# Rescheduling the scalar engine's gated-output copies in the mixer, earlier activation loads in the first expert stage, and a denser combine schedule in the last stage

A Trainium2 kernel in raw Bass, reviewed for correctness before it was run.

## The reference

~~~python
import numpy as np
import jax
import jax.numpy as jnp
def _softmax(x, axis=-1):
    return jax.nn.softmax(x, axis=axis)
def _gelu(x):
    return jax.nn.gelu(x, approximate=True)
def _silu(x):
    return jax.nn.silu(x)
def _sigmoid(x):
    return jax.nn.sigmoid(x)
def _layernorm(x, axis=-1, eps=1e-05):
    m = jnp.mean(x, axis=axis, keepdims=True)
    v = jnp.var(x, axis=axis, keepdims=True)
    return (x - m) / jnp.sqrt(v + eps)
def _scatter_add(tgt, idx, src, axis=0):
    return tgt.at[idx].add(src)
def _segment_sum(src, seg, n):
    return jax.ops.segment_sum(src, seg, n)
kernel_name = 'mk_macaron_d1_jaxref_r8_90f061'
def setup_inputs(seed: int=0):
    np.random.seed(seed)
    _w = jnp.asarray
    def _L0_attn_setup():
        import jax, jax.numpy as jnp
        import numpy as np
        D_MODEL = 128
        EXPAND = 2
        HEADDIM = 64
        D_STATE = 128
        D_CONV = 4
        D_INNER = EXPAND * D_MODEL
        NHEADS = D_INNER // HEADDIM
        CONV_DIM = D_INNER + 2 * D_STATE
        EPS = 1e-05
        def _causal_depthwise_conv(u, w, b):
            B, L, C = u.shape
            up = jnp.pad(u, ((0, 0), (D_CONV - 1, 0), (0, 0)))
            y = b
            for k in range(D_CONV):
                y = y + up[:, k:k + L, :] * w[:, k]
            return y
        def _rms(v):
            return v * jax.lax.rsqrt(jnp.mean(v * v, axis=-1, keepdims=True) + EPS)
        key = jax.random.key(seed)
        ks = jax.random.split(key, 8)
        d_in_proj = 2 * D_INNER + 2 * D_STATE + NHEADS
        x = jax.random.normal(ks[0], (2, 256, D_MODEL), jnp.float32)
        W_in = jax.random.normal(ks[1], (D_MODEL, d_in_proj), jnp.float32) * D_MODEL ** (-0.5)
        conv_w = jax.random.normal(ks[2], (CONV_DIM, D_CONV), jnp.float32) * 0.2
        conv_b = jnp.zeros((CONV_DIM,), jnp.float32)
        dt = jnp.exp(jax.random.uniform(ks[3], (NHEADS,), jnp.float32, minval=np.log(0.001), maxval=np.log(0.1)))
        dt_bias = dt + jnp.log(-jnp.expm1(-dt))
        A_log = jnp.log(jax.random.uniform(ks[4], (NHEADS,), jnp.float32, minval=1.0, maxval=16.0))
        D = jnp.ones((NHEADS,), jnp.float32)
        norm_w = jnp.ones((D_INNER,), jnp.float32)
        W_out = jax.random.normal(ks[5], (D_INNER, D_MODEL), jnp.float32) * D_INNER ** (-0.5)
        return dict(x=x, W_in=W_in, conv_w=conv_w, conv_b=conv_b, dt_bias=dt_bias, A_log=A_log, D=D, norm_w=norm_w, W_out=W_out)
    _L0_attn_in = _L0_attn_setup()
    def _L0_ffn_setup():
        import jax, jax.numpy as jnp
        import numpy as np
        TOP_K = 2
        key = jax.random.key(seed)
        k0, k1, k2, k3, k4 = jax.random.split(key, 5)
        B, S, D, H, E = (4, 256, 128, 256, 8)
        x = jax.random.normal(k0, (B, S, D), dtype=jnp.float32)
        router_w = jax.random.normal(k1, (E, D), dtype=jnp.float32) * D ** (-0.5)
        w_gate = jax.random.normal(k2, (E, D, H), dtype=jnp.float32) * D ** (-0.5)
        w_up = jax.random.normal(k3, (E, D, H), dtype=jnp.float32) * D ** (-0.5)
        w_down = jax.random.normal(k4, (E, H, D), dtype=jnp.float32) * H ** (-0.5)
        return {'x': x, 'router_w': router_w, 'w_gate': w_gate, 'w_up': w_up, 'w_down': w_down}
    _L0_ffn_in = _L0_ffn_setup()
    _d = {'L0_attn_x': _L0_attn_in['x'], 'L0_attn_W_in': _L0_attn_in['W_in'], 'L0_attn_conv_w': _L0_attn_in['conv_w'], 'L0_attn_conv_b': _L0_attn_in['conv_b'], 'L0_attn_dt_bias': _L0_attn_in['dt_bias'], 'L0_attn_A_log': _L0_attn_in['A_log'], 'L0_attn_D': _L0_attn_in['D'], 'L0_attn_norm_w': _L0_attn_in['norm_w'], 'L0_attn_W_out': _L0_attn_in['W_out'], 'L0_ffn_router_w': _L0_ffn_in['router_w'], 'L0_ffn_w_gate': _L0_ffn_in['w_gate'], 'L0_ffn_w_up': _L0_ffn_in['w_up'], 'L0_ffn_w_down': _L0_ffn_in['w_down']}
    _x0 = _d['L0_attn_x']
    _d['L0_attn_x'] = jax.random.normal(jax.random.fold_in(jax.random.key(seed), 1), (8, 1024, 128), dtype=_x0.dtype)
    del _x0
    return _d
def reference(L0_attn_x, L0_attn_W_in, L0_attn_conv_w, L0_attn_conv_b, L0_attn_dt_bias, L0_attn_A_log, L0_attn_D, L0_attn_norm_w, L0_attn_W_out, L0_ffn_router_w, L0_ffn_w_gate, L0_ffn_w_up, L0_ffn_w_down):
    def _L0_attn_ref(x, W_in, conv_w, conv_b, dt_bias, A_log, D, norm_w, W_out):
        import jax, jax.numpy as jnp
        import numpy as np
        D_MODEL = 128
        EXPAND = 2
        HEADDIM = 64
        D_STATE = 128
        D_CONV = 4
        D_INNER = EXPAND * D_MODEL
        NHEADS = D_INNER // HEADDIM
        CONV_DIM = D_INNER + 2 * D_STATE
        EPS = 1e-05
        def _causal_depthwise_conv(u, w, b):
            B, L, C = u.shape
            up = jnp.pad(u, ((0, 0), (D_CONV - 1, 0), (0, 0)))
            y = b
            for k in range(D_CONV):
                y = y + up[:, k:k + L, :] * w[:, k]
            return y
        def _rms(v):
            return v * jax.lax.rsqrt(jnp.mean(v * v, axis=-1, keepdims=True) + EPS)
        b, l, _ = x.shape
        zxbcdt = x @ W_in
        z = zxbcdt[..., :D_INNER]
        xBC = zxbcdt[..., D_INNER:D_INNER + CONV_DIM]
        dt = jax.nn.softplus(zxbcdt[..., -NHEADS:] + dt_bias)
        xBC = jax.nn.silu(_causal_depthwise_conv(xBC, conv_w, conv_b))
        xs = xBC[..., :D_INNER].reshape(b, l, NHEADS, HEADDIM)
        Bm = xBC[..., D_INNER:D_INNER + D_STATE]
        Cm = xBC[..., D_INNER + D_STATE:]
        A = -jnp.exp(A_log)
        decay = jnp.exp(dt * A)
        def step(h, inp):
            dec_t, dt_t, x_t, B_t, C_t = inp
            h = h * dec_t[:, :, None, None] + (dt_t[:, :, None] * x_t)[..., None] * B_t[:, None, None, :]
            y_t = jnp.einsum('bhpn,bn->bhp', h, C_t)
            return (h, y_t)
        h0 = jnp.zeros((b, NHEADS, HEADDIM, D_STATE), x.dtype)
        xs_t = (decay.transpose(1, 0, 2), dt.transpose(1, 0, 2), xs.transpose(1, 0, 2, 3), Bm.transpose(1, 0, 2), Cm.transpose(1, 0, 2))
        _, ys = jax.lax.scan(step, h0, xs_t)
        y = ys.transpose(1, 0, 2, 3) + D[None, None, :, None] * xs
        y = y.reshape(b, l, D_INNER)
        y = _rms(y * jax.nn.silu(z)) * norm_w
        out = y @ W_out
        return _rms(out) + x
    def _L0_ffn_ref(x, router_w, w_gate, w_up, w_down):
        import jax, jax.numpy as jnp
        import numpy as np
        TOP_K = 2
        B, S, D = x.shape
        E = router_w.shape[0]
        xt = x.reshape(-1, D)
        logits = xt @ router_w.T
        topk_vals, topk_idx = jax.lax.top_k(logits, TOP_K)
        g = jax.nn.sigmoid(topk_vals)
        g = g / (g.sum(axis=-1, keepdims=True) + 1e-10)
        out = jnp.zeros_like(xt)
        for e in range(E):
            ge = jnp.sum(jnp.where(topk_idx == e, g, jnp.zeros_like(g)), axis=-1)
            h = jax.nn.silu(xt @ w_gate[e]) * (xt @ w_up[e])
            out = out + ge[:, None] * (h @ w_down[e])
        return out.reshape(B, S, D)
    x = L0_attn_x
    x = x + 0.5 * _L0_ffn_ref(_layernorm(x, axis=-1), L0_ffn_router_w, L0_ffn_w_gate, L0_ffn_w_up, L0_ffn_w_down)
    x = x + _L0_attn_ref(_layernorm(x, axis=-1), L0_attn_W_in, L0_attn_conv_w, L0_attn_conv_b, L0_attn_dt_bias, L0_attn_A_log, L0_attn_D, L0_attn_norm_w, L0_attn_W_out)
    x = x + 0.5 * _L0_ffn_ref(_layernorm(x, axis=-1), L0_ffn_router_w, L0_ffn_w_gate, L0_ffn_w_up, L0_ffn_w_down)
    return x
_drawn_inputs = setup_inputs
def setup_inputs(seed=0):
    import zlib
    import numpy as np
    out = dict(_drawn_inputs(seed))
    spreads = {'L0_attn_conv_b': (0.0, 0.1), 'L0_attn_D': (1.0, 0.2), 'L0_attn_norm_w': (1.0, 0.2)}
    factors = {'L0_attn_A_log': 52.552}
    for name, (base, spread) in spreads.items():
        noise = np.random.default_rng([zlib.crc32(name.encode()), seed]).standard_normal(out[name].shape)
        drawn = base * np.exp(spread * noise) if base else spread * noise
        out[name] = jnp.asarray(drawn.astype(out[name].dtype))
    for name, factor in factors.items():
        out[name] = (out[name] * factor).astype(out[name].dtype)
    return out
~~~

## The kernel before

This version passed the check below.

Parts that the change does not touch are left out, as marked.

~~~python
import concourse.bass as bass
from concourse import mybir
from contextlib import ExitStack
P = 128
D = 128
BATCH, SEQ = 8, 1024
N = BATCH * SEQ
TILES = N // P
E = 8
H = 256
WROW = 4 * H + 4 * D
DOWN = 4 * H
LN_EPS = 1e-5
INNER = 2 * D
HEADS, HD = 4, 64
STATE = 128
CONV = INNER + 2 * STATE
CH = CONV // P
CONV_K = 4
ZW = INNER + HEADS
CT = SEQ // P
FLOOR = -110.0
SPARE = E // 2
XB = 4
# ... lines 25 to 28 left out
ALU = mybir.AluOpType
ACT = mybir.ActivationFunctionType
AX = mybir.AxisListType
ds = bass.ds
class Group:
    def __init__(self, index, first, tiles, pair, x_home, y_home):
        self.index, self.first, self.tiles, self.pair = index, first, tiles, pair
        self.x_home, self.y_home = x_home, y_home
# ... lines 37 to 45 left out
X_HOMES = (16, 20, 16, 24)
Y_HOMES = (8, 16, 16, 16, 24)
# ... lines 48 to 50 left out
MOST = max(Y_HOMES)
SOON = 2 * SEQ // P
# ... lines 53 to 64 left out
def build(nc, io, out):
    ctx = ExitStack()
    with ctx:
        def sb(name, shape, dt=fp32):
            return ctx.enter_context(nc.sbuf_tensor(name, shape, dt))
        def sem(name):
            return ctx.enter_context(nc.semaphore(name))
        b_x = ctx.enter_context(nc.psum_tensor("bank0", [P, 512], fp32))
        b_r = ctx.enter_context(nc.psum_tensor("bank1", [P, 512], fp32))
        b_gu = [ctx.enter_context(nc.psum_tensor(f"banks{2 + 2 * i}", [P, 1024], fp32)) for i in range(2)]
        b_h = ctx.enter_context(nc.psum_tensor("bank6", [P, 512], fp32))
        b_dn = ctx.enter_context(nc.psum_tensor("bank7", [P, 512], fp32))
# ... lines 77 to 99 left out
        SIDE = CH * SEQ + CT * ZW
        shared = sb("shared", [P, 2 * SIDE], f32r)
        w_res = shared[:, 0:E * WROW].rearrange("p (e f) -> p e f", e=E)
        w_dram = nc.dram_tensor("w_split", (E * P, WROW), fp32, kind="Internal").ap()
        xd_dram = [nc.dram_tensor(f"x_dispatched{h}", ((2 * (n + SPARE) - 1) * P, D), fp32, kind="Internal").ap()
                   for h, n in enumerate(X_HOMES)]
        yd_dram = [nc.dram_tensor(f"y_dispatched{h}", ((2 * (n + SPARE) - 1) * P, D), fp32, kind="Internal").ap()
# ... lines 107 to 117 left out
        class Norms:
# ... lines 119 to 152 left out
            def act(self, act, b, h, rstd=None, shift=None):
# ... lines 154 to 158 left out
                last.then_inc(self.s_done, 1)
            def plus(self, act, b, h, more=None, shift=None):
                more = self.more[:] if more is None else more
                shift = self.shift[:] if shift is None else shift
# ... lines 163 to 192 left out
        class MixerWeights:
            STEPS = CONV_K + 2
# ... lines 195 to 229 left out
            def clamp_a(self, dve):
                dve.wait_ge(self.s_a_in, 16)
                nc.vector.tensor_scalar(neg_a[:], neg_a[:], 88.0, None, ALU.min).then_inc(self.s_al, 1)
            def exp_a(self, act):
                act.wait_ge(self.s_al, 1)
# ... lines 235 to 238 left out
        class Setup:
            FILLS = [(0, 0, 23), (1, 0, 23), (2, 0, 31), (0, 23, 39), (1, 23, 47), (3, 0, 55), (2, 31, 39)]
            def __init__(self):
# ... lines 242 to 249 left out
                self.s_fill = [sem(f"filled{n}") for n in range(len(self.FILLS))]
            def load_x(self, sp, b):
                sp.dma_start(x_sb[:, CT * b:CT * b + CT, :],
                             io["x"][b * SEQ:(b + 1) * SEQ, :].rearrange("(t p) d -> p t d", p=P)).then_inc(self.s_x[b], 16)
            def load_raw(self, sp, e):
                raw = w_res[:, e, :].bitcast(fp32)
# ... lines 256 to 353 left out
        class Router:
# ... lines 355 to 473 left out
            def select(self, dve, c, g):
                n = g.tiles
                need(dve, self.s_cnt, g.index)
                nc.vector.tensor_tensor(self.selb[:, 0:n, :], self.sel[:, 0, 0:n, :], self.sel[:, 1, 0:n, :], ALU.add
                                        ).then_inc(self.s_selb, 1)
                dve.wait_ge(self.s_selb, g.index + 1)
                c(nc.vector.tensor_reduce(self.base[:], self.selb[:, 0:n, :].rearrange("p t e -> p e t"), AX.X, ALU.add))
                nc.vector.tensor_copy(self.tsum[:], self.base[:]).then_inc(self.s_ts, 1)
            def counts(self, pe, g, ps, ps_total):
                n = g.tiles
                pe.wait_ge(self.s_selb, g.index + 1)
                need(pe, self.s_cread, g.index)
                s = self.selb
                pe.matmul(ps, before_bf[:], s[:, 0:n, :].rearrange("p t e -> p (t e)"), start=True, stop=False)
                for j in range(n - 1):
                    pe.matmul(ps[:, (j + 1) * E:].rearrange("p (t e) -> p t e", e=E), ones_bf[:],
                              bc(s[:, j:j + 1, :], [P, n - 1 - j, E]), start=False, stop=(j == n - 2))
                pe.wait_ge(self.s_ts, g.index + 1)
                pe.matmul(ps_total, ones_bf[:], self.tsum[:], start=True, stop=True).then_inc(self.s_cnt, 1)
            def needs(self, dve, c, g, ps_total):
                n = g.tiles
                dve.wait_ge(self.s_ts, g.index + 1)
                dve.wait_ge(self.s_cnt, g.index + 1)
                c(nc.vector.tensor_copy(self.count[:], ps_total))
                ns = [P, E, n]
# ... lines 499 to 502 left out
            def bases(self, dve, c, g, ps):
# ... lines 504 to 508 left out
                nc.vector.tensor_tensor(at, ps.rearrange("p (j e) -> p j e", e=E), bc(self.base[:].unsqueeze(1), full), ALU.add
                                        ).then_inc(self.s_cread, 1)
                dve.wait_ge(self.s_cread, g.index + 1)
            def rows(self, dve, c, g, k):
                n = g.tiles
# ... lines 514 to 530 left out
            def sigmoid(self, act, groups):
                tiles = slice(groups[0].first, groups[-1].end)
                act.wait_ge(self.s_selb, groups[-1].index + 1)
                nc.scalar.activation(gate[:, :, tiles], self.best[:, :, tiles], ACT.Sigmoid).then_inc(self.s_gt, 1)
            def gates(self, dve, c, groups, made):
# ... lines 536 to 544 left out
            def scatter(self, pool, g, t, apart=False):
                if t == g.first:
                    pool.wait_ge(self.s_row, g.index + 1)
                for k in range(2):
                    sent = self.s_sent[2 * (t % 2) + k]
# ... lines 550 to 562 left out
        class Experts:
# ... lines 564 to 612 left out
            def registers(self, pe, i):
                g = self.group[i]
                if (i - g.pair) % 4 == 0:
                    pe.wait_ge(self.router.s_tab, g.index + 1)
                    last = min(i + 4, g.pair_end)
                    values = nc.values_load_multi_w_load_instructions(
# ... lines 619 to 673 left out
            def hidden_high(self, act, i):
# ... lines 675 to 677 left out
                nc.scalar.activation(self.hh[i % 2][:, 0:n, :], b_h[:, 0:n * P].rearrange("p (u f) -> p u f", f=P), ACT.Copy
                                     ).then_inc(self.s_hh, 1)
            def x_high(self, act, i):
                act.wait_ge(self.s_tr, i + 1)
                need(act, self.s_gu, i - 2)
# ... lines 683 to 785 left out
        def mixer(tmp, r, s_w2, setup, first_rows, kept, stored, gates1):
            def tb(name, shape, dt=fp32):
                return tmp.enter_context(nc.sbuf_tensor(name, shape, dt))
# ... lines 789 to 855 left out
            B = BATCH
            groups = [(k, h) for h in range(2) for k in range(CH)]
            CONVS = [[(1, 3)], [(1, 4)], [(1, 5)], [(1, 6)], [(1, 7)], [], [(2, 0), (2, 1)], [(2, 2)]]
            EARLY = (2, 0)
            ZSTEPS = CT // 2
            ROUTED = BATCH - 1
            STATS, NORM, TURN, LOGITS, CHOOSE, COUNTS, ROWS, TABLE = (6, 7), 10, 11, 13, 14, 15, 16, 20
            LAST_OF = {g.end // CT - 1: g for g in LAYER2}
            GROUP_OF = [g for g in LAYER2 for _ in range(g.tiles // CT)]
            KS = CT // 2
            SEND = [CT * g.end // CT + COUNTS + 1 for g in LAYER2[0:2]]
            FREE = TILES - 2 * CT + 5
# ... lines 868 to 877 left out
            AHEAD = 2 * CT + 6
            with nc.Block(no_gpsimd_drain=True) as block:
# ... lines 880 to 918 left out
                def _(pe):
# ... lines 920 to 1002 left out
                    def turn_y(t):
                        pe.wait_ge(s_y, t + 1)
                        if t < FREE:
                            pe.wait_ge(s_st, t + 1)
                        else:
                            pe.wait_ge(s_ce, 8 * B)
                            pe.wait_ge(s_yc, t - 1)
# ... lines 1010 to 1030 left out
                    for t in range(TILES):
                        b, c = divmod(t, CT)
                        more = b + 1 < B
                        if t + 1 < TILES:
                            front(t + 1)
                        if c == 5 and b + 2 < B:
                            turn(b + 2)
                        convs = [(b + ahead, g) for ahead, g in CONVS[c] if b + ahead < B and (ahead, g) != EARLY]
                        if convs:
                            conv(*convs[0], 0, 1)
                        if t > FREE:
                            mid(t)
                            count(t)
                        if t >= 1:
                            turn_y(t - 1)
                        if more and c < ZSTEPS:
                            zdt(b + 1, 2 * c)
                        for n, (seq, g) in enumerate(convs):
                            conv(seq, g, 2 if n == 0 else 0)
                        if t >= 1:
                            project(t - 1)
                        if t <= FREE:
                            count(t)
                            mid(t)
                        if more and c < ZSTEPS:
                            zdt(b + 1, 2 * c + 1)
                        for q in range(ROUTED):
                            if since(t, q, LOGITS) == 0:
# ... lines 1059 to 1061 left out
                                g_read[0] = (r.s_lread, q + 1)
                        if c == 5 and b + 2 < B:
                            conv(b + 2, EARLY[1])
                        for q in range(ROUTED):
# ... lines 1066 to 1074 left out
                def _(act):
                    def x_high(b):
                        for h in range(2):
                            act.wait_ge(s_z, CT * b)
# ... lines 1079 to 1111 left out
                        i = t % 2
                        b, c = divmod(t, CT)
                        act.wait_ge(s_tk, t + 1)
                        if t >= 2:
                            act.wait_ge(s_mid, t - 1)
                            act.wait_ge(s_xd, t - 1)
                        n = INNER + STATE
                        nc.scalar.activation(tok[i][:, 0:n], b_tok[:, 0:n], ACT.Copy).then_inc(s_tc, 1)
                        if c == 0:
                            if b >= 2:
                                act.wait_ge(s_y, CT * (b - 1))
                            nc.scalar.activation(exs[b % 2][:].rearrange("p k c h -> p (k c h)"),
                                                 b_tok[:, n:n + 2 * CT * HEADS], ACT.Exp)
                        act.wait_ge(s_sg, t + 1)
                        nc.scalar.activation(seg[i][:].rearrange("p h i -> p (h i)"), b_seg[:], ACT.Exp).then_inc(s_eg, 1)
                    def y_copy(t):
                        act.wait_ge(s_yt, t + 1)
                        if t >= 1:
                            act.wait_ge(s_o, t)
                        nc.scalar.activation(yT[:], turned_y(t), ACT.Copy).then_inc(s_yc, 1)
                        if t % CT == 0 and t >= 2 * CT:
                            act.wait_ge(s_x2, t // CT - 1)
                        if t >= 1:
                            act.wait_ge(s_q1, t)
                        nc.scalar.activation(junk[:], y[t % 2][:].rearrange("p h d -> p (h d)"), ACT.Square,
                                             accum_out=ssq[t // CT % 2][:, t % CT:t % CT + 1]).then_inc(s_q1, 1)
                    def out_copy(t):
                        b, c = divmod(t, CT)
                        act.wait_ge(s_o, t + 1)
                        nc.scalar.activation(ob[b % 2][:, c, :], b_z[:, 0:D], ACT.Copy)
                        if t >= 1:
                            act.wait_ge(s_q2, t)
                        nc.scalar.activation(junk2[:], b_z[:, 0:D], ACT.Square,
                                             accum_out=ssq2[b % 2][:, c:c + 1]).then_inc(s_q2, 1)
                    gates1.sigmoid(act, fetched_later)
                    for g in range(8):
                        conv_copy(0, g)
                        z_copy(0, g)
                        if g in (2, 3):
                            norms.plus(act, 0, g - 2)
                        if g in (4, 5):
                            act.wait_ge(norms.s_factors, 2)
                            norms.act(act, 1, g - 4)
                    x_high(1)
                    dt_exp(0)
                    silus(0)
                    mask(0)
                    mask(1)
                    conv_copy(1, 0)
                    conv_copy(1, 1)
                    front(0)
                    for h in range(2):
                        norms.plus(act, 1, h)
                    conv_copy(1, 2)
                    for t in range(TILES):
                        b, c = divmod(t, CT)
                        more = b + 1 < B
                        if t + 1 < TILES:
                            front(t + 1)
                        if c == 5:
                            y_copy(t - 1)
                            if b + 2 < B:
                                x_high(b + 2)
                        if t + 2 < TILES:
                            mask(t + 2)
                        if t >= 1 and c != 5:
                            y_copy(t - 1)
                        if more and c < ZSTEPS:
                            z_copy(b + 1, 2 * c)
                        for ahead, g in CONVS[c]:
                            if b + ahead < B:
                                conv_copy(b + ahead, g)
                        if more and c == 5:
                            silus(b + 1)
                        if t >= 1:
                            out_copy(t - 1)
                        if more and c < ZSTEPS:
                            z_copy(b + 1, 2 * c + 1)
                        for q in range(ROUTED):
                            h = since(t, q, TURN)
                            if h in (0, 1):
# ... lines 1193 to 1196 left out
                            if half in (0, 1):
                                act.wait_ge(s_fac, q + 3)
                                for n in (2 * half, 2 * half + 1):
                                    r.normed(act, KS * q + n, CT * q, rstd3[:, 2 * CT:], shift2[:, CT:])
                        if more and c == 4:
                            dt_exp(b + 1)
                        if b + 2 < B and c in (3, 4):
                            act.wait_ge(s_fac, b + 1)
                            norms.act(act, b + 2, c - 3, rstd3[:, CT:2 * CT], shift2[:, 0:CT])
                        if b + 2 < B and c in (6, 7):
                            norms.plus(act, b + 2, c - 6, rstd_one[:], shift2[:, 0:CT])
                    y_copy(TILES - 1)
                    out_copy(TILES - 1)
                @block.vector
                def _(dve):
                    ch = Chain(dve, norms.s_chain, norms.chained)
                    rc = Chain(dve, r.s_ch)
                    def residual(t):
                        if t >= SOON:
                            combine.dve(dve, t)
                            combine.wait_done(dve, t + 1)
                        norms.stats(ch, t)
                    def x_low(b):
                        for h in range(2):
                            turned.low(dve, b, h, b_acc[h][:])
                    def dt_raw(b):
# ... lines 1223 to 1226 left out
                        ch(nc.vector.tensor_scalar(e3[:], d[:], -1.0, None, ALU.mult))
                        nc.vector.tensor_tensor(e1[:], d[:], e3[:], ALU.max).then_inc(s_d0, 1)
                    def dt_end(b):
                        d = dt[b % 2]
# ... lines 1231 to 1238 left out
                        ch(nc.vector.scalar_tensor_tensor(out=e3[:], in0=e3[:], scalar=2.0, in1=e2[:], op0=ALU.add, op1=ALU.mult))
                        ch(nc.vector.scalar_tensor_tensor(out=d[:], in0=d[:], scalar=0.0, in1=e3[:], op0=ALU.max, op1=ALU.add))
                        ch(nc.vector.tensor_tensor(da[b % 2][:], d[:], bc(neg_a[:].unsqueeze(1), [P, CT, HEADS]), ALU.mult))
                        nc.vector.tensor_scalar(da[b % 2][:], da[b % 2][:], FLOOR, None, ALU.max).then_inc(s_da, 1)
                        dve.wait_ge(s_da, b + 1)
                    def mix(t):
# ... lines 1245 to 1262 left out
                    def after_mid(t):
# ... lines 1264 to 1271 left out
                        if c:
                            nc.vector.tensor_tensor(state[:], stmp[:], up, ALU.add).then_inc(s_st, 1)
                        else:
                            nc.vector.tensor_copy(state[:], up).then_inc(s_st, 1)
                        if t >= 2:
# ... lines 1277 to 1279 left out
                        if c:
                            ch(nc.vector.tensor_tensor(y[i][:], yo, bc(exs[b % 2][:, 0, c, :].unsqueeze(2), hd), ALU.mult))
                            ch(nc.vector.tensor_tensor(y[i][:], y[i][:], xsd[i][:], ALU.add))
                            nc.vector.tensor_tensor(y[i][:], y[i][:], yd, ALU.add).then_inc(s_yd, 1)
                        else:
                            nc.vector.tensor_tensor(y[i][:], xsd[i][:], yd, ALU.add).then_inc(s_yd, 1)
                        dve.wait_ge(s_yd, t + 1)
# ... lines 1287 to 1384 left out
        R_LG, R_TOT = 2 * P, 2 * P + MOST * E
# ... lines 1386 to 1392 left out
        CLOSE = (0, 0, 1, 1, 1, 2, 2, 2, 3, 3, 4)
        EVEN = (0, 0, 1, 1, 2, 3, 3, 3, 4, 5, 5)
        WIDE = (0, 1, 2, 2, 3, 4, 4, 5, 6, 7, 8)
        AHEAD_OF_PAIRS = (0, 0, 1, 1, 2, 3, 3, 3, 4, 4, 5)
# ... lines 1397 to 1435 left out
        class Beside(Placing):
            def __init__(self, r, g, part, part_first, taken, start, stages, norm_first=None):
                self.part, self.start = part, start
                self.norm_first = part_first if norm_first is None else norm_first
                self.k0 = part_first // 2
                self.nk = g.end // 2 - self.k0
                super().__init__(r, g, part_first, taken, start + self.nk, stages)
            def pe(self, pe, i):
# ... lines 1444 to 1446 left out
                if k == 0:
                    need(pe, self.r.s_lread, self.taken)
                    need(pe, self.r.s_cread, self.g.index)
                if 0 <= k < self.nk:
                    self.r.turn(pe, self.k0 + k, b_rx, 1)
# ... lines 1452 to 1458 left out
        def first_stage(tmp, mixer_weights, setup):
            def tb(name, shape, dt=fp32):
                return tmp.enter_context(nc.sbuf_tensor(f"f1_{name}", shape, dt))
            r = Router("r1", tb, LAYER1, gate)
            combine = Combine(tb, 0, LAYER1)
            early = LAYER1[2]
            warm = tb("warm", [P, 1])
            fetched_here = [g for g in LAYER1 if g.first < SOON]
            beside = [Placing(r, early, early.first, early.index, -3, AHEAD_OF_PAIRS)]
            for g, start, stages in zip(LAYER1[3:], (4, 17), (EVEN, WIDE)):
                beside.append(Beside(r, g, g.index, g.first, g.index, start, stages))
            ex = Experts("e1", tb, LAYER1, r, beside[-1].bases_read + 1)
            WEIGHTS = 38
            BACK = PAIRS1 - SOON - 12
            def released(g):
                return LAYER1[g.index - 3].pair_end if g.index >= 3 else -1
            LOADS = 26
            STATS = range(3, 3 + 7)
            MOMENTS = {1: (0, 1, 2), 2: (10, 11, 14)}
            LAG = 8
# ... lines 1479 to 1484 left out
            def first_counts_at(g):
                bank = first_banks[g.index]
                return bank[:, 0:g.tiles * E], bank[:, R_TOT:R_TOT + E]
            def granules(g):
                return range(g.first // 2, g.end // 2)
            with nc.Block(no_gpsimd_drain=True) as block:
                @block.sync
                def _(sp):
                    setup.load_x(sp, 0)
                    sp.dma_start(rw_sb[:], io["router_wT"]).then_inc(setup.s_rw, 16)
                    setup.load_x(sp, 1)
                    setup.fill(sp, 0)
                    setup.load_x(sp, 2)
                    setup.load_x(sp, 3)
                    for e in range(E):
                        setup.load_raw(sp, e)
                    setup.fill(sp, 1)
                    setup.load_x(sp, 4)
                    setup.load_x(sp, 5)
                    sp.wait_ge(setup.s_split, 3)
                    setup.fill(sp, 2)
                    for i in range(PAIRS1 + LAG):
                        if i < PAIRS1:
                            ex.load(sp, i)
                        if i in (8, 10):
                            setup.load_x(sp, 6 if i == 8 else 7)
                        if i >= LAG:
                            ex.store(sp, i - LAG)
                    sp.wait_ge(setup.s_wst, 16 * E)
                @block.gpsimd
                def _(pool):
                    setup.pool(pool)
                    for g in LAYER1:
                        setup.wait_filled(pool, g.index)
                        for t in range(g.first, g.end):
                            r.scatter_paced(pool, ex, g, t, released(g))
                    for t in range(SOON):
                        if t in (g.first for g in LAYER1):
                            ex.wait_stored(pool, group_with(t).pair_end)
                        pool.wait_ge(ex.s_gu, BACK + t + 1)
                        combine.pool(pool, t, True)
                    turned.pad(pool)
                @block.tensor
                def _(pe):
                    pe.wait_ge(setup.s_const, 1)
                    pe.wait_ge(setup.s_rw, 16)
                    for g in LAYER1[0:2]:
                        for k in granules(g):
                            r.turn(pe, k, prologue_bank(k), 4)
                            if k > g.first // 2:
                                r.logits(pe, k - 1, logits_at(g, k - 1), g.index)
                        r.logits(pe, g.end // 2 - 1, logits_at(g, g.end // 2 - 1), g.index)
                        r.counts(pe, g, *first_counts_at(g))
                    for k in granules(early):
                        r.turn(pe, k, prologue_bank(k), 4)
                        if k > early.first // 2:
                            r.logits(pe, k - 1, logits_at(early, k - 1), early.index)
                    r.logits(pe, early.end // 2 - 1, logits_at(early, early.end // 2 - 1), early.index)
                    for i in range(-3, PAIRS1 + 2):
                        if i == 0:
# ... lines 1545 to 1554 left out
                def _(act):
                    def normalise(g):
                        for k in granules(g):
                            r.norm(act, k, g.index, g.first)
                            if k > g.first // 2:
                                r.xT_copy(act, k - 1, prologue_bank(k - 1))
# ... lines 1561 to 1570 left out
                    for i in range(-3, PAIRS1 + 2):
# ... lines 1572 to 1574 left out
                        if i in (6, 10):
                            setup.fill(act, 3 if i == 6 else 4)
                        if i >= 6 and i % 8 == 6 and i // 8 < E:
                            setup.store(act, i // 8)
                        if i == PAIRS1 - 1:
# ... lines 1580 to 1588 left out
                def _(dve):
                    c = Chain(dve, r.s_ch)
                    ln_chain = Chain(dve, norms.s_chain)
                    def loaded(g):
                        for b in range(g.first // CT, (g.end + CT - 1) // CT):
                            dve.wait_ge(setup.s_x[b], 16)
                    def choose(g):
                        r.take(dve, g.first, g.tiles, g.first, b_r[:, R_LG:R_LG + g.tiles * E], g.index)
                        for k in range(2):
                            r.choose(dve, c, g, k)
# ... lines 1599 to 1606 left out
                    for g in LAYER1[0:2]:
                        loaded(g)
                        r.stats(dve, c, range(g.first, g.end), g.first)
                        r.moments(dve, c, g.first, g.tiles)
                    dve.wait_ge(setup.s_const, 1)
                    choose(LAYER1[0])
                    place(LAYER1[0])
                    loaded(LAYER1[2])
                    r.stats(dve, c, range(LAYER1[2].first, LAYER1[2].end), LAYER1[2].first)
                    r.moments(dve, c, LAYER1[2].first, LAYER1[2].tiles)
                    choose(LAYER1[1])
                    place(LAYER1[1])
                    mixer_weights.clamp_a(dve)
                    for e in range(E):
                        setup.low(dve, e)
                    for i in range(-3, PAIRS1 + 2):
                        ex.dve_step(dve, i)
                        for s in beside:
                            s.dve(dve, c, i)
                        if i == -3:
                            loaded(LAYER1[3])
                            r.stats(dve, c, range(LAYER1[3].first, LAYER1[3].end), LAYER1[3].first)
                        if i in STATS:
                            g = LAYER1[4]
                            if i == STATS[0]:
                                loaded(g)
                            at = g.first + 3 * (i - STATS[0])
                            r.stats(dve, c, range(at, min(at + 3, g.end)), g.first)
                        for n in (1, 2):
                            g = LAYER1[2 + n]
                            s = slice(0, g.tiles)
                            if i == MOMENTS[n][0]:
                                r.aggregate(c, s)
                            if i == MOMENTS[n][1]:
                                r.first_guess(dve, c, g.first, s)
                            if i == MOMENTS[n][2]:
                                r.refined(dve, c, s)
                        if i == -3:
                            mixer_weights.negate_a(dve, c)
                        if i == 51:
                            r.gates(dve, c, fetched_here, 1)
                        if i == WEIGHTS:
                            mixer_weights.start(dve)
                        if i >= WEIGHTS and i % 2 == 0 and (i - WEIGHTS) // 2 < mixer_weights.STEPS:
                            mixer_weights.dve(dve, (i - WEIGHTS) // 2)
                        if i >= PAIRS1:
                            turned.low(dve, 0, i - PAIRS1, first_bank[i - PAIRS1])
                        t = i - BACK - 4
                        if 0 <= t < SOON:
                            combine.dve(dve, t)
                        if 1 <= t <= CT:
                            combine.wait_done(dve, t)
                            norms.stats(ln_chain, t - 1)
                        if t == CT + 1:
# ... lines 1661 to 1667 left out
        def last_stage(tmp, r, s_w2, setup, first_rows, last_rows):
            combine = Combine(lambda name, shape, dt=fp32: tmp.enter_context(nc.sbuf_tensor(f"f2_{name}", shape, dt)), 1, LAYER2)
            s_out = sem("out_stored")
            last = LAYER2[3]
            beside = [Beside(r, LAYER2[2], 0, CT * (BATCH - 2), BATCH - 2, -1, CLOSE),
                      Beside(r, last, 1, last.first, BATCH - 1, 7, WIDE, CT * (BATCH - 2))]
            ex = Experts("e2", lambda name, shape, dt=fp32: tmp.enter_context(nc.sbuf_tensor(f"e2_{name}", shape, dt)),
                         LAYER2, r, beside[1].bases_read + 1, first_rows)
            ex.s_w = s_w2
            SIGMOID = beside[1].known
            GATES = SIGMOID + 1
            LAG = 8
            SETTLED = 3
            LANDING = 3
            FIRST_SENT = beside[0].rows_known
            ALL_SENT = FIRST_SENT + TILES - LAYER2[2].first
            FETCH = []
            for g in LAYER2:
                for t in range(g.first, g.end):
                    FETCH.append(max(g.pair_end + SETTLED, FETCH[-1] + 1 if FETCH else ALL_SENT))
            with nc.Block(no_gpsimd_drain=True) as block:
                @block.sync
                def _(sp):
                    def store_out(t):
                        combine.wait_done(sp, t + 2)
                        sp.dma_start(out[t * P:(t + 2) * P, :].rearrange("(t p) d -> p t d", p=P),
                                     x_sb[:, t:t + 2, :]).then_inc(s_out, 16)
                    stored = 0
                    for i in range(PAIRS2 + LAG):
                        if i < PAIRS2:
                            ex.load(sp, i)
                        if i >= LAG:
                            ex.store(sp, i - LAG)
                        while stored < TILES and FETCH[stored + 1] + LANDING + LAG < i:
                            store_out(stored)
                            stored += 2
                    for t in range(stored, TILES, 2):
                        store_out(t)
                    sp.wait_ge(s_out, 16 * TILES // 2)
                @block.gpsimd
                def _(pool):
                    setup.wait_filled(pool, 6)
                    for g in LAYER2[2:]:
                        for t in range(g.first, g.end):
                            r.scatter_paced(pool, ex, g, t, FIRST_SENT + t - LAYER2[2].first)
                    for g in LAYER2:
                        ex.wait_stored(pool, g.pair_end)
                        for t in range(g.first, g.end):
                            if FETCH[t] < PAIRS2:
                                pool.wait_ge(ex.s_gu, FETCH[t] + 1)
                            combine.pool(pool, t, FETCH[t] < PAIRS2)
                @block.tensor
                def _(pe):
                    for i in range(-2, PAIRS2 + 2):
                        if i == 0:
                            pe.wait_ge(ex.s_w, 16 * E)
                        ex.pe_step(pe, i)
                        for s in beside:
                            s.pe(pe, i)
                @block.scalar
                def _(act):
                    for i in range(-2, PAIRS2 + 2):
                        ex.act_step(act, i)
                        for s in beside:
                            s.act(act, i)
                        if i == SIGMOID:
                            r.sigmoid(act, LAYER2)
                @block.vector
                def _(dve):
                    c = Chain(dve, r.s_ch, r.chained)
                    for i in range(-2, PAIRS2 + 2):
                        ex.dve_step(dve, i)
                        if i == -2:
                            last_rows.factors(dve, Chain(dve, norms.s_chain, norms.chained), r)
                        if i == -1:
                            last_rows.finish(dve, r)
                        for s in beside:
                            s.dve(dve, c, i)
                        if i in (0, 1):
                            at = last.first + 4 * i
                            r.stats(dve, c, range(at, at + 4), CT * (BATCH - 2))
                        if i == 2:
                            r.moments(dve, c, CT * (BATCH - 2), CT, CT)
                        if i == GATES:
                            r.gates(dve, c, LAYER2, 1)
                        if i - LANDING in FETCH:
                            combine.dve(dve, FETCH.index(i - LANDING))
                    for t in range(TILES):
                        if FETCH[t] + LANDING > PAIRS2 + 1:
                            combine.dve(dve, t)
        setup = Setup()
        with ExitStack() as tmp:
            mixer_weights = MixerWeights(lambda name, shape, dt=fp32: tmp.enter_context(nc.sbuf_tensor(name, shape, dt)))
            stored, gates1 = first_stage(tmp, mixer_weights, setup)
        with ExitStack() as tmp:
            r2 = Router("r2", lambda name, shape, dt=fp32: tmp.enter_context(nc.sbuf_tensor(f"r2_{name}", shape, dt)), LAYER2)
            s_w2 = sem("e2_weights_loaded")
            def kept(name, shape, dt=fp32):
                return tmp.enter_context(nc.sbuf_tensor(f"kept_{name}", shape, dt))
            first_rows = FirstRows(kept, LAYER2[0])
            last_rows = LastRows(kept)
            with ExitStack() as inner:
                mixer(inner, r2, s_w2, setup, first_rows, last_rows, stored, gates1)
            last_stage(tmp, r2, s_w2, setup, first_rows, last_rows)
_INS = ['x', 'router_wT', 'w_gate', 'w_up', 'w_down', 'W_in', 'conv_wT', 'conv_bT', 'dt_bias', 'A_log', 'D', 'norm_wT', 'W_out']
def kernel(**inputs):
# ... lines 1774 to 1784 left out
    for name in _INS:
        a = np.ascontiguousarray(given[name])
        arrays[f"in_{name}_dram"] = a
        io[name] = nc.dram_tensor(f"in_{name}_dram", a.shape, mybir.dt.from_np(a.dtype), kind="ExternalInput").ap()
    out = nc.dram_tensor("out_dram", (N, D), fp32, kind="ExternalOutput").ap()
# ... lines 1790 to 1793 left out
~~~

## The change

The change shortens waits at three points. In the mixer, the scalar engine's `y_copy` is split into `yT_copy` and `y_squares`, so that near the end of a sequence the transposed output reaches TensorE before the next tile's front work, and in the tail after `FREE` the whole copy precedes the mask. In the first stage the last two `x` loads are issued sooner, and VectorE waits only for the sequence that each statistics step reads. In the last stage, gathers are paced at five steps per six tiles, and VectorE may combine several tiles in one step.

~~~diff
--- before.py
+++ after.py
@@ -1123,19 +1123,23 @@
                             nc.scalar.activation(exs[b % 2][:].rearrange("p k c h -> p (k c h)"),
                                                  b_tok[:, n:n + 2 * CT * HEADS], ACT.Exp)
                         act.wait_ge(s_sg, t + 1)
                         nc.scalar.activation(seg[i][:].rearrange("p h i -> p (h i)"), b_seg[:], ACT.Exp).then_inc(s_eg, 1)
-                    def y_copy(t):
+                    def yT_copy(t):
                         act.wait_ge(s_yt, t + 1)
                         if t >= 1:
                             act.wait_ge(s_o, t)
                         nc.scalar.activation(yT[:], turned_y(t), ACT.Copy).then_inc(s_yc, 1)
+                    def y_squares(t):
                         if t % CT == 0 and t >= 2 * CT:
                             act.wait_ge(s_x2, t // CT - 1)
                         if t >= 1:
                             act.wait_ge(s_q1, t)
                         nc.scalar.activation(junk[:], y[t % 2][:].rearrange("p h d -> p (h d)"), ACT.Square,
                                              accum_out=ssq[t // CT % 2][:, t % CT:t % CT + 1]).then_inc(s_q1, 1)
+                    def y_copy(t):
+                        yT_copy(t)
+                        y_squares(t)
                     def out_copy(t):
                         b, c = divmod(t, CT)
                         act.wait_ge(s_o, t + 1)
                         nc.scalar.activation(ob[b % 2][:, c, :], b_z[:, 0:D], ACT.Copy)
@@ -1165,17 +1169,21 @@
                     conv_copy(1, 2)
                     for t in range(TILES):
                         b, c = divmod(t, CT)
                         more = b + 1 < B
+                        if more and c == 6:
+                            yT_copy(t - 1)
                         if t + 1 < TILES:
                             front(t + 1)
-                        if c == 5:
+                        if c == 5 or t > FREE:
                             y_copy(t - 1)
-                            if b + 2 < B:
-                                x_high(b + 2)
+                        if c == 5 and b + 2 < B:
+                            x_high(b + 2)
                         if t + 2 < TILES:
                             mask(t + 2)
-                        if t >= 1 and c != 5:
+                        if more and c == 6:
+                            y_squares(t - 1)
+                        elif t >= 1 and c != 5 and t <= FREE:
                             y_copy(t - 1)
                         if more and c < ZSTEPS:
                             z_copy(b + 1, 2 * c)
                         for ahead, g in CONVS[c]:
@@ -1505,10 +1513,10 @@
                     setup.fill(sp, 2)
                     for i in range(PAIRS1 + LAG):
                         if i < PAIRS1:
                             ex.load(sp, i)
-                        if i in (8, 10):
-                            setup.load_x(sp, 6 if i == 8 else 7)
+                        if i in (3, 5):
+                            setup.load_x(sp, 6 if i == 3 else 7)
                         if i >= LAG:
                             ex.store(sp, i - LAG)
                     sp.wait_ge(setup.s_wst, 16 * E)
                 @block.gpsimd
@@ -1627,11 +1635,10 @@
                             loaded(LAYER1[3])
                             r.stats(dve, c, range(LAYER1[3].first, LAYER1[3].end), LAYER1[3].first)
                         if i in STATS:
                             g = LAYER1[4]
-                            if i == STATS[0]:
-                                loaded(g)
                             at = g.first + 3 * (i - STATS[0])
+                            dve.wait_ge(setup.s_x[min(at + 2, TILES - 1) // CT], 16)
                             r.stats(dve, c, range(at, min(at + 3, g.end)), g.first)
                         for n in (1, 2):
                             g = LAYER1[2 + n]
                             s = slice(0, g.tiles)
@@ -1683,9 +1690,9 @@
             ALL_SENT = FIRST_SENT + TILES - LAYER2[2].first
             FETCH = []
             for g in LAYER2:
                 for t in range(g.first, g.end):
-                    FETCH.append(max(g.pair_end + SETTLED, FETCH[-1] + 1 if FETCH else ALL_SENT))
+                    FETCH.append(max(g.pair_end + SETTLED, ALL_SENT + 1 + t * 5 // 6))
             with nc.Block(no_gpsimd_drain=True) as block:
                 @block.sync
                 def _(sp):
                     def store_out(t):
@@ -1714,9 +1721,9 @@
                         ex.wait_stored(pool, g.pair_end)
                         for t in range(g.first, g.end):
                             if FETCH[t] < PAIRS2:
                                 pool.wait_ge(ex.s_gu, FETCH[t] + 1)
-                            combine.pool(pool, t, FETCH[t] < PAIRS2)
+                            combine.pool(pool, t)
                 @block.tensor
                 def _(pe):
                     for i in range(-2, PAIRS2 + 2):
                         if i == 0:
@@ -1749,10 +1756,11 @@
                         if i == 2:
                             r.moments(dve, c, CT * (BATCH - 2), CT, CT)
                         if i == GATES:
                             r.gates(dve, c, LAYER2, 1)
-                        if i - LANDING in FETCH:
-                            combine.dve(dve, FETCH.index(i - LANDING))
+                        for t in range(TILES):
+                            if i - LANDING == FETCH[t]:
+                                combine.dve(dve, t)
                     for t in range(TILES):
                         if FETCH[t] + LANDING > PAIRS2 + 1:
                             combine.dve(dve, t)
         setup = Setup()
~~~

## The check

The check is the build for the chip, then a run in the instruction-level simulator with its race detector on. The run must end, and the outputs must be finite and agree with the reference within bounds. The ways it can end:

A. it passes
B. a data race: two accesses to the same memory (SBUF, PSUM or DRAM) that nothing orders, a PSUM bank conflict among them
C. a semaphore race: a wait that different increments can meet, or an increment or clear that is not ordered with a wait and can change what the wait sees
D. deadlock or hang: instructions wait on each other for ever, whether the build finds the cycle, the simulator stops, or the run times out
E. NaN or inf turns up in an output or on the way
F. wrong values: finite, but they differ from the reference by more than the check allows
G. a read of memory that was never written or still holds another tile's data, or an access out of bounds
H. the build refuses the kernel: no space, an operand or instruction that the hardware rules do not allow, or a check of the builder such as low-precision accumulation
I. the chip stops the program with an error

## The review, before the run

**Mixer, scalar engine: which branches run on each trip.** The constants are `TILES = 64`, `CT = 8`, `B = 8`, `FREE = 64 - 16 + 5 = 53`. The first new branch, `if more and c == 6: yT_copy(t - 1)`, runs at t = 6, 14, 22, 30, 38, 46 and 54. At t = 54, b is 6 and `more` is `7 < 8`, which is true. The second branch, `if c == 5 or t > FREE: y_copy(t - 1)`, runs at c = 5 and at t = 54 to 63. The two sets meet at t = 54.

On that trip the engine issues `yT_copy(53)`, `front(55)`, `y_copy(53)` (both halves), `mask(56)`, and then `y_squares(53)` under `if more and c == 6`. Tile 53 is therefore copied twice and squared twice. The `elif ... t <= FREE` does not exclude this case, because the `c == 6` arm is tested first.

**`yT` and `s_yc`.** `yT` is a single buffer. ACT writes it, and the PE reads it in `project`. The guard against overwriting it is `act.wait_ge(s_o, t)`, which means that the previous tile's projection is done.

The second `yT_copy(53)` waits only for `s_yt >= 54` and `s_o >= 53`. Both already hold, so nothing places it after `project(53)`, which reads the first copy. The waits of `front(55)` between the two copies (`s_tk`, `s_mid`, `s_xd`, `s_sg`) appear to come from PE and GpSimd work issued before that projection. The second write also has no completion wait on the first write.

The count is then one too high: `s_yc` is 55 after tile 53, where it should be 54. The body of `project` is not shown, but its natural wait is `s_yc >= t + 1`. `project(54)` would then pass on the duplicate and read `yT` while or before `yT_copy(54)` writes it. Every later projection would be one copy early, so the values would be wrong too. `turn_y` also waits on this semaphore (`s_yc, t - 1`) and is released one copy early.

**`junk`, `ssq`, `s_q1`.** Each Square waits for `s_q1 >= t` before reusing `junk`, so the author orders writes even within one engine. Both Squares of tile 53 wait for 53. The second is not ordered behind the first on `junk` or on the `ssq` column. `s_q1` is also one ahead afterwards.

**Other c = 6 trips.** At t = 6 to 46, `yT_copy(t-1)` and `y_squares(t-1)` each run once. `yT_copy` before `front(t+1)` needs PE `turn_y(t-1)`. That follows PE `front(t+1)`, which should need ACT's `front(t)` and `mask(t+1)`, both from the previous ACT trip. No cycle is visible. In the tail, `y_copy` before `mask(t+2)` needs nothing from that mask.

**First stage.** `load_x(6)` and `load_x(7)` move earlier on SP and add no wait. The statistics steps take three tiles and wait for the sequence of the last one. Sequences are eight tiles long, so an earlier step or `loaded(LAYER1[3])` covers the lower sequence when a step straddles two. This is safe.

**Last stage.** `FETCH` stays non-decreasing and may repeat. The new loop over `t` serves repeats, where `FETCH.index` would have found only the first. The remainder loop covers exactly `FETCH[t] + LANDING > PAIRS2 + 1`. `ex.wait_stored(pool, g.pair_end)` still guards the gathers. `combine.pool(pool, t)` needs a default third argument; its definition is not shown, which leaves a small build risk.

**Least trusted place.** Trip t = 54 of the scalar loop. All waits are `>=` and the extra increments only raise counts, so a hang is unlikely. The increments of `s_yc` all come from one engine's ordered stream, so the likely report is unordered access to `yT`, or to `junk`, before any comparison of values.

Chances: A 4%, B 79%, C 5%, D 4%, E 1%, F 4%, G 1%, H 2%, I 0%.

Forecast: B

## The result

The version failed with a data race.

~~~text
RaceCondition: Single-core race (core 0)
WRITE(yT) without proper synchronization with prior op WRITE(yT) which is Activation instruction #1404, but this WRITE is only synchronized with Activation instructions through #1396.
Prior Instruction I-17780 : ACT Activation wait:S[m_out]>=53 out=[dt.float32@yT_set:[[256, 128], [1, 256]]] in=[dt.float32@bank1_set:[[512, 128], [1, 256]], 0, 1, 0] func=ActivationFunctionType.Copy  update:S[m_y_copied]++1
Current Instruction I-17789 : ACT Activation wait:S[m_out]>=53 out=[dt.float32@yT_set:[[256, 128], [1, 256]]] in=[dt.float32@bank1_set:[[512, 128], [1, 256]], 0, 1, 0] func=ActivationFunctionType.Copy  update:S[m_y_copied]++1
~~~

## The repair

A later version passed the same check. Against the failing version:

~~~diff
--- before.py
+++ after.py
@@ -1168,19 +1168,19 @@
                         norms.plus(act, 1, h)
                     conv_copy(1, 2)
                     for t in range(TILES):
                         b, c = divmod(t, CT)
                         more = b + 1 < B
                         if more and c == 6:
                             yT_copy(t - 1)
                         if t + 1 < TILES:
                             front(t + 1)
-                        if c == 5 or t > FREE:
+                        if c == 5 or t > FREE and not (more and c == 6):
                             y_copy(t - 1)
                         if c == 5 and b + 2 < B:
                             x_high(b + 2)
                         if t + 2 < TILES:
                             mask(t + 2)
                         if more and c == 6:
                             y_squares(t - 1)
                         elif t >= 1 and c != 5 and t <= FREE:
                             y_copy(t - 1)
~~~

## Why

The fault is two guards in the scalar engine's loop that both hold on one trip. The new guard at the top, `if more and c == 6:`, calls `yT_copy(t - 1)`. The widened guard below it, `if c == 5 or t > FREE:`, calls `y_copy(t - 1)`, which contains `yT_copy(t - 1)` again.

`FREE = TILES - 2 * CT + 5` is 64 - 16 + 5 = 53. At t = 54, `divmod(t, CT)` gives b = 6 and c = 6, and `more` is 7 < 8, so the first guard holds. Since 54 > 53, the second holds too. No other trip meets both: the first guard fires at t = 6, 14, 22, 30, 38, 46 and 54, and only the last of these exceeds 53. At t = 62, c is 6 but b is 7, so `more` is false.

On trip 54 the engine therefore issues `yT_copy(53)`, `front(55)`, `yT_copy(53)` with `y_squares(53)` from `y_copy`, `mask(56)`, and `y_squares(53)` once more. Both copies carry the wait `act.wait_ge(s_o, t)` with t = 53. The message shows this: its two instructions have the same wait, `S[m_out]>=53`, the same source, the same destination and the same update of `m_y_copied`.

For different tiles this wait is enough. By its use in `out_copy`, `s_o` at t means that the projection of tile t - 1 is done. That projection consumed the previous copy, so the previous write to `yT` had finished. In the second copy of tile 53 the same wait vouches only for the copy of tile 52. Nothing that the engine awaited after the first copy showed that copy to be complete: the tool counts the engine as synchronised with its own instructions through #1396, while the first copy is #1404. Program order on the scalar engine is not accepted here as completion, so the second write to `yT` races with the first. Which instruction #1396 is cannot be told from the printed lines.

The repair is the one condition `if c == 5 or t > FREE and not (more and c == 6):`. Python reads it as `c == 5 or (t > FREE and not (...))`. At t = 54 it is false, so tile 53 gets one `yT_copy` at the top of the trip and one `y_squares` after `mask(56)`. At t = 62 `more` is false, so `y_copy(61)` still runs from this guard. Each tile is now copied and squared once.

This is a cure, not a silencing. It removes the extra write, and with it the extra increments of `s_yc` and `s_q1`. In the failing version the calls to `yT_copy` number 65 for 64 tiles, counting the `y_copy(TILES - 1)` after the loop.

The split of `y_copy`, the `t <= FREE` on the `elif`, the earlier `load_x` calls, the statistics wait, the new `FETCH` formula and the `combine` changes are all kept in the version that passed. They are not the fault.

The evidence does not settle what the second `y_squares(53)` or the surplus counts would have done, because the run stopped at the first report. The body of `project` is left out, so the wait through which a surplus `s_yc` would release it early is an inference.

## On a chip

The two reported writes copy the same tile by two like instructions, so that pair alone may do no harm; nothing shown measures it. The code does give `s_yc` one increment too many, so if `project` waits on that count, as its place suggests, TensorE could read `yT` before the next tile's copy lands and give wrong values; this rests on the code and an unseen wait, not run.

## The review in hindsight

The review was right, in both letter and place. The deciding step was to put numbers into the guards: `FREE` = 53, the list of trips for `more and c == 6`, and the remark that the two sets meet at t = 54. From there it saw that both copies wait for the same `s_o >= 53` and wrote that the second write "also has no completion wait on the first write", which is the race reported.

It gave more room to the overlap with `project(53)` reading `yT` and to the surplus of `s_yc`. Those follow from the same double call, but the tool stopped earlier, at the write after a write. What it says of later projections rests on a wait it had to suppose, and it marked that as such. Its view that the first-stage edits were safe, and that the last-stage edits left no more than a small build risk, agrees with the repaired version, which keeps them and passes.

## What to carry to other kernels

When a call is moved under several guards by trip number, list the trips on which each guard holds and check that every tile is served exactly once, above all where a periodic guard meets a range guard. A wait that orders one tile's write after the previous tile's does not order a repeated write of the same tile, because the count it asks for has already been reached. Two writes in program order on the scalar engine were not enough for the race detector here: check that some awaited semaphore, or an explicit drain between the two, shows that the first has completed.
